# A change to a kernel

A Trainium2 kernel in Tile for eight cores. Each change is traced through the code before it is run; then its result is given, and at the end why.

## The inputs

From the reference program:

~~~python
kernel_name = 'mk_seq_preln_d1_jaxref_r8_6dc7f8'
~~~

The reference program's inputs, by name, type and shape, before any split over the cores:

~~~text
L0_attn_x: bfloat16 [32, 256, 128]
L0_attn_conv_w: bfloat16 [3, 128]
L0_attn_W_bc: bfloat16 [128, 32]
L0_attn_b_bc: bfloat16 [32]
L0_attn_W_dt: bfloat16 [128, 8]
L0_attn_b_dt: bfloat16 [8]
L0_attn_W_dtp: bfloat16 [8, 128]
L0_attn_b_dtp: bfloat16 [128]
L0_attn_A_log: bfloat16 [128, 16]
L0_attn_Dcoeff: bfloat16 [128]
L0_ffn_ln1_g: bfloat16 [128]
L0_ffn_ln1_b: bfloat16 [128]
L0_ffn_w1: bfloat16 [512, 128]
L0_ffn_b1: bfloat16 [512]
L0_ffn_ln2_g: bfloat16 [512]
L0_ffn_ln2_b: bfloat16 [512]
L0_ffn_w2: bfloat16 [128, 512]
L0_ffn_b2: bfloat16 [128]
~~~

## The kernel

This version passes the check below.

~~~python
from concourse import mybir
import concourse.bass as bass
from concourse.masks import make_identity
F32 = mybir.dt.float32
BF = mybir.dt.bfloat16
AF = mybir.ActivationFunctionType
ALU = mybir.AluOpType
EPS = 1e-5
NS = 16
NU = 32
NA = 24
def input_shard_spec():
    return {"L0_attn_x": (("core_a", "core_b", "hbm"), None, None)}
def kernel(tc, ins, outs):
    with tc.manual_schedule():
        _body(tc, ins, outs)
def _body(tc, ins, outs):
    nc = tc.nc
    V, S, P, PE = nc.vector, nc.scalar, nc.gpsimd, nc.tensor
    out = outs[0]
    I = {k.replace("L0_attn_", "").replace("L0_ffn_", "f_"): (v[:] if len(v.shape) == 1 else v) for k, v in ins.items()}
    x = I["x"]
    with tc.sbuf_pool(name="cst", bufs=1) as cst, \
            tc.sbuf_pool(name="hp", bufs=8) as hp, \
            tc.psum_pool(name="pb", bufs=3) as pb, \
            tc.psum_pool(name="pacc", bufs=2) as pacc, \
            tc.psum_pool(name="pm", bufs=3) as pm:
        def T(shape, dt, name):
            return cst.tile(shape, dt, name=name)
        def M(shape, dt, name):
            return pm.tile(shape, dt, name=name, tag="m")
        def row(name):
            return I[name].unsqueeze(0)
        xs = T([128, 4, 2, 128], BF, "xs")
        xv = x.rearrange("b (p j) d -> p b j d", j=2)
        erc = T([3, 128], BF, "erc")
        er2 = T([2, 128], BF, "er2")
        w1 = T([128, 4, 128], BF, "w1")
        w2 = T([128, 4, 128], BF, "w2")
        wdt = T([128, 8], BF, "wdt")
        wdtp = T([8, 128], BF, "wdtp")
        bdt = T([8, 1], BF, "bdt")
        wbc = T([128, 32], BF, "wbc")
        bbr = T([128, 32], BF, "bbr")
        bcc = T([16, 1], BF, "bcc")
        alog = T([128, 16], BF, "alog")
        lr = T([10, 128], BF, "lr")
        b1z = T([128, 4, 128], BF, "b1z")
        b2r = T([128, 128], BF, "b2r")
        D_ = nc.sync.dma_start
        D_(out=xs[:, 0:2], in_=xv[:, 0:2])
        S.dma_start(out=erc[:], in_=I["conv_w"][:, :])
        S.preload_act_table_set("sqrt_and_others")
        D_(out=wdt[:], in_=I["W_dt"][:, :])
        D_(out=wdtp[:], in_=I["W_dtp"][:, :])
        D_(out=bdt[:], in_=I["b_dt"].unsqueeze(1))
        D_(out=er2[0:1, :], in_=row("b_dtp"))
        D_(out=er2[1:2, :], in_=row("Dcoeff"))
        D_(out=wbc[:], in_=I["W_bc"][:, :])
        D_(out=xs[:, 2:4], in_=xv[:, 2:4])
        D_(out=bbr[:], in_=row("b_bc").to_broadcast([128, 32]))
        D_(out=bcc[:], in_=I["b_bc"][16:32].unsqueeze(1))
        D_(out=w1[:], in_=I["f_w1"].rearrange("(k p) d -> p k d", p=128))
        D_(out=w2[:].rearrange("p k d -> p (k d)"), in_=I["f_w2"][:, :])
        ident = T([128, 128], BF, "ident")
        make_identity(nc, ident[:])
        eps = T([128, 1], F32, "eps")
        P.memset(eps[:], EPS)
        P.dma_start(out=alog[:], in_=I["A_log"][:, :])
        xhT = T([128, 4, 258], BF, "xhT")
        P.memset(xhT[:, :, 0:1], 0.0)
        P.memset(xhT[:, :, 257:258], 0.0)
        av = T([128, NA, 2, 256], F32, "av")
        P.memset(av[:, :, :, 0:1], 0.0)
        nhalf = T([128, 4], F32, "nhalf")
        P.memset(nhalf[:], -0.5)
        ebase = T([128, 16], F32, "ebase")
        P.memset(ebase[:], 2.718281828459045)
        m32 = T([128, 32], BF, "m32")
        m32b = T([128, 32], BF, "m32b")
        P.tensor_tensor(out=m32[:], in0=ident[:, 0:32], in1=ident[:, 32:64], op=ALU.add)
        P.tensor_tensor(out=m32b[:], in0=ident[:, 64:96], in1=ident[:, 96:128], op=ALU.add)
        P.tensor_tensor(out=m32[:], in0=m32[:], in1=m32b[:], op=ALU.add)
        mask = T([128, 32, 16], BF, "mask")
        nident = T([128, 128], BF, "nident")
        ones = T([128, 512], BF, "ones")
        onf = T([128, 128], F32, "onf")
        xT = T([128, 8, 4, 128], BF, "xT")
        V.memset(xT[:, 0:4], 0.0)
        xh = T([128, 8, 128], BF, "xh")
        st = T([128, 8, 6], F32, "st")
        mv = T([128, 8, 2], F32, "mv")
        rs = T([128, 8], F32, "rs")
        u = T([128, 4, 256], BF, "u")
        dt = T([128, 4, 256], BF, "dt")
        bt = T([128, 8, 16], BF, "bt")
        D = T([128, 8, 32, 16], BF, "D")
        cT = T([16, 4, 256], BF, "cT")
        cb = [T([128, 16, 2, 256], BF, f"cb{h}") for h in range(2)]
        ec = T([128, 3], F32, "ec")
        ec2 = T([128, 2], F32, "ec2")
        dg = T([128, 4, 128], BF, "dg")
        wdtT = T([8, 128], BF, "wdtT")
        wc = T([128, 128], BF, "wc")
        bz = T([128, 1], F32, "bz")
        bcf = T([16, 1], F32, "bcf")
        An = T([128, 16], F32, "An")
        xsg = xs[:].rearrange("p b j d -> p (b j) d")
        def bn(gs):
            for g in gs:
                V.bn_stats(out=st[:, g], in_=xsg[:, g])
            for g in gs:
                V.bn_aggr(out=mv[:, g], in_=st[:, g])
        def apply(g, e):
            e.tensor_scalar(out=xh[:, g], in0=xsg[:, g], scalar1=mv[:, g, 0:1], scalar2=rs[:, g:g + 1],
                            op0=ALU.subtract, op1=ALU.mult)
        def trx(pt, g):
            PE.transpose(pt, xh[:, g], ident[:])
        def evx(b, pt, e):
            (e.tensor_copy if e is V else e.copy)(
                out=xhT[:, b, 1:257].rearrange("d (p j) -> d j p", j=2), in_=pt)
        def conv(pcv, b, nb=1):
            for k in range(3):
                PE.matmul(pcv, lhsT=dg[:, k], rhs=xhT[:, b:b + nb, k:k + 256], start=(k == 0), stop=(k == 2))
        def tj(ap, j):
            return ap.rearrange("d (p j) -> d j p", j=2)[:, j]
        def bmm(h):
            pbt = M([128, 4, 16], F32, f"pbt{h}")
            for g in range(4):
                PE.matmul(pbt[:, g], lhsT=tj(u[:, 2 * h + g // 2], g % 2), rhs=wbc[:, 0:16], start=True, stop=True)
            V.tensor_tensor(out=bt[:, 4 * h:4 * h + 4], in0=pbt[:],
                            in1=bbr[:, 0:16].unsqueeze(1).to_broadcast([128, 4, 16]), op=ALU.add)
        def mkD(h, n0, n1):
            w = n1 - n0
            V.tensor_tensor(out=D[:, 4 * h:4 * h + 4, :, n0:n1],
                            in0=bt[:, 4 * h:4 * h + 4, n0:n1].unsqueeze(2).to_broadcast([128, 4, 32, w]),
                            in1=mask[:, :, n0:n1].unsqueeze(1).to_broadcast([128, 4, 32, w]), op=ALU.mult)
        def cmm(h, e):
            pct = M([128, 512], F32, f"pct{h}")
            PE.matmul(pct[0:16, :], lhsT=wbc[:, 16:32], rhs=u[:, 2 * h:2 * h + 2].rearrange("d b t -> d (b t)"),
                      start=True, stop=True)
            o = cT[:, 2 * h:2 * h + 2].rearrange("n b t -> n (b t)")
            if e is V:
                V.tensor_scalar(out=o, in0=pct[0:16, :], scalar1=bcf[:], scalar2=None, op0=ALU.add)
            else:
                S.activation(out=o, in_=pct[0:16, :], func=AF.Identity, bias=bcf[:])
            for n in range(NS):
                D_(out=cb[h][:, n].rearrange("p b t -> p (b t)"),
                   in_=cT[n:n + 1, 2 * h:2 * h + 2].rearrange("n b t -> n (b t)").unsqueeze(1).to_broadcast([1, 128, 512]))
        def dtT(pd, b):
            for j in range(2):
                PE.transpose(pd[:, j], tj(dt[:, b], j), ident[:])
        def mulx(pd, g0, ng):
            for s in range(4):
                p = slice(32 * s, 32 * s + 32)
                V.tensor_tensor(out=xT[p, g0:g0 + ng, s], in0=pd[p], in1=xh[p, g0:g0 + ng], op=ALU.mult)
        accs = []
        def acc_init(h):
            acc = accs[h]
            PE.matmul(acc[:], lhsT=ident[:], rhs=xs[:, 2 * h:2 * h + 2], start=True, stop=False, skip_group_check=True)
            for g in range(4):
                PE.matmul(acc[:, g // 2, g % 2], lhsT=tj(xhT[:, 2 * h + g // 2, 1:257], g % 2),
                          rhs=dg[:, 3], start=False, stop=False, skip_group_check=True)
        def prod_a01(k):
            S.activation(out=av[:, k, :, 1:256], in_=dt[:, 0:2, 1:256], func=AF.Exp, scale=An[:, k:k + 1])
        def prod_a23(n):
            i, sg = divmod(n, 2)
            S.activation(out=av[:, i:17 + i:16, sg, 1:256], in_=dt[:, 2:4, 1:256], func=AF.Exp,
                         scale=An[:, n:n + 1])
        def prod_a(m):
            prod_a01(m) if m < 16 else prod_a23(m - 16)
        def slot(k):
            return k if k < 16 else (k - 16 if k < 24 else k - 8)
        warm = pb.tile([128, 512], F32, name="warm", tag="b")
        def dummy(n, wt=None):
            for _ in range(n):
                PE.matmul((warm if wt is None else wt)[:], lhsT=xT[:, 0, 0], rhs=xT[:, 0], start=True, stop=True)
        dummy(4)
        pe_ = M([128, 512], BF, "pe_")
        PE.transpose(pe_[:, 0:3], erc[:], ident[0:3, 0:3])
        S.copy(out=ec[:], in_=pe_[:, 0:3])
        pw_ = M([128, 512], BF, "pw_")
        PE.transpose(pw_[0:8, 0:128], wdt[:], ident[:])
        dummy(3)
        for b in range(2):
            sl = slice(2 * b, 2 * b + 2)
            bn([2 * b, 2 * b + 1])
            S.activation(out=rs[:, sl], in_=mv[:, sl, 1], func=AF.Sqrt, bias=eps[:])
        S.copy(out=wdtT[:], in_=pw_[0:8, 0:128])
        S.preload_act_table_set("silu_and_others")
        V.reciprocal(out=rs[:, 0:2], in_=rs[:, 0:2])
        P.tensor_copy(out=mask[:], in_=m32[:].unsqueeze(2).to_broadcast([128, 32, 16]))
        P.tensor_tensor(out=An[:], in0=ebase[:], in1=alog[:], op=ALU.pow)
        P.tensor_scalar(out=An[:], in0=An[:], scalar1=-1.0, scalar2=None, op0=ALU.mult)
        pts = [pb.tile([128, 2, 128], BF, name=f"pt{b}", tag="b") for b in range(2)]
        pcvs = [M([128, 1, 256], F32, f"pcv0{b}") for b in range(2)]
        pc_ = pb.tile([128, 512], F32, name="pc_", tag="b")
        for b in range(2):
            if b:
                V.reciprocal(out=rs[:, 2:4], in_=rs[:, 2:4])
            for j in range(2):
                apply(2 * b + j, V)
                trx(pts[b][:, j], 2 * b + j)
            if b == 0:
                for k in range(3):
                    V.tensor_scalar(out=dg[:, k], in0=ident[:], scalar1=ec[:, k:k + 1], scalar2=None, op0=ALU.mult)
        PE.matmul(pc_[:, 0:128], lhsT=wdtT[:], rhs=wdtp[:], start=True, stop=True)
        PE.matmul(pc_[:, 128:129], lhsT=wdtp[:], rhs=bdt[:], start=True, stop=True)
        S.copy(out=wc[:], in_=pc_[:, 0:128])
        for b in range(2):
            evx(b, pts[b][:], V)
            conv(pcvs[b][:], b)
        for b in range(2):
            S.activation(out=u[:, b], in_=pcvs[b][:, 0], func=AF.Silu)
        S.preload_act_table_set("softplus")
        bn(range(4, 8))
        V.tensor_scalar(out=rs[:, 4:8], in0=mv[:, 4:8, 1], scalar1=EPS, scalar2=None, op0=ALU.add)
        PE.transpose(pw_[:, 128:130], er2[:], ident[0:2, 0:2])
        V.tensor_copy(out=ec2[:], in_=pw_[:, 128:130])
        V.tensor_tensor(out=bz[:], in0=pc_[:, 128:129], in1=ec2[:, 0:1], op=ALU.add)
        V.tensor_copy(out=bcf[:], in_=bcc[:])
        P.tensor_scalar(out=dg[:, 3], in0=ident[:], scalar1=ec2[:, 1:2], scalar2=None, op0=ALU.mult)
        pzs = [pacc.tile([128, 256], F32, name=f"pz0{b}", tag="acc") for b in range(2)]
        for b in range(2):
            PE.matmul(pzs[b][:], lhsT=wc[:], rhs=u[:, b], start=True, stop=True)
        bmm(0)
        mkD(0, 0, 8)
        cmm(0, V)
        for b in range(2):
            S.activation(out=dt[:, b], in_=pzs[b][:], func=AF.Softplus, bias=bz[:])
        S.preload_act_table_set("exp_and_others")
        for b in range(2):
            pd = pb.tile([128, 2, 128], BF, name=f"pd{b}", tag="b")
            dtT(pd, b)
            mulx(pd, 2 * b, 2)
        P.tensor_tensor(out=rs[:, 4:8], in0=rs[:, 4:8], in1=nhalf[:], op=ALU.pow)
        for g in range(4, 8):
            apply(g, P)
        P.memset(ones[:], 1.0)
        P.memset(onf[:], 1.0 / 65536.0)
        P.memset(xT[:, 4:8], 0.0)
        P.memset(b1z[:], 0.0)
        P.tensor_scalar(out=nident[:], in0=ident[:], scalar1=-1.0, scalar2=None, op0=ALU.mult)
        accs.extend(pacc.tile([128, 2, 2, 128], F32, name=f"acc{h}", tag="acc") for h in range(2))
        acc_init(0)
        def segs(k):
            if k < 16:
                return [(0, k), (1, k)]
            b, i = divmod(k - 16, 8)
            return [(2 + b, 2 * i), (2 + b, 2 * i + 1)]
        bps = {}
        def prod_b(k):
            bb = pb.tile([128, 2, 4, 32, 2], F32, name=f"b{k}", tag="b")
            for i, (b, n) in enumerate(segs(k)):
                for j in range(2):
                    for s in range(4):
                        PE.matmul(bb[:, i, s, :, j], lhsT=xT[:, 2 * b + j, s], rhs=D[:, 2 * b + j, :, n],
                                  start=True, stop=True)
            bps[k] = bb
        def scan(k):
            hh = hp.tile([128, 2, 256], BF, name=f"h{k}", tag="h")
            V.tensor_tensor_scan(out=hh[:].rearrange("p b t -> p (b t)"),
                                 data0=av[:, slot(k)].rearrange("p b t -> p (b t)"),
                                 data1=bps.pop(k)[:].rearrange("p b s c j -> p (b s c j)"),
                                 initial=0.0, op0=ALU.mult, op1=ALU.add)
            return hh
        def cmult(k, hh, e):
            ch = hp.tile([128, 2, 256], BF, name=f"ch{k}", tag="ch")
            if k < 16:
                c = cb[0][:, k]
            else:
                b, i = divmod(k - 16, 8)
                c = cb[1][:, 2 * i:2 * i + 2, b]
            e.tensor_tensor(out=ch[:], in0=hh[:], in1=c, op=ALU.mult)
            return ch
        def ysum(k, ch):
            for i, (b, n) in enumerate(segs(k)):
                for j in range(2):
                    PE.matmul(accs[b // 2][:, b % 2, j], lhsT=tj(ch[:, i], j),
                              rhs=ident[:], start=False, stop=(n == NS - 1), skip_group_check=True)
        wsum = T([128, 2], F32, "wsum")
        wabs = T([128, 512], BF, "wabs")
        alp = T([128, 2], F32, "alp")
        ia = T([128, 4], F32, "ia")
        thr = T([128, 2, 2], F32, "thr")
        gt = [T([128, 4, 128], BF, f"gt{i}") for i in range(2)]
        lt = [T([128, 4, 128], BF, f"lt{i}") for i in range(2)]
        lc = T([128, 10], F32, "lc")
        gb = T([128, 2], F32, "gb")
        w1T = T([128, 4, 128], BF, "w1T")
        t2T = T([128, 4, 128], BF, "t2T")
        w2g = T([128, 4, 128], BF, "w2g")
        w2c = T([128, 4, 128], BF, "w2c")
        lb = T([128, 4, 128], BF, "lb")
        wm = T([128, 128], BF, "wm")
        bc = T([128, 128], F32, "bc")
        ws = [w1, w2]
        def late_loads():
            D_(out=lr[0:1, :], in_=row("f_ln1_g"))
            D_(out=lr[1:2, :], in_=row("f_ln1_b"))
            D_(out=lr[2:6, :], in_=I["f_ln2_g"].rearrange("(k p) -> k p", p=128))
            D_(out=lr[6:10, :], in_=I["f_ln2_b"].rearrange("(k p) -> k p", p=128))
            D_(out=b2r[:], in_=row("f_b2").to_broadcast([128, 128]))
            D_(out=b1z[0:1].rearrange("o k p -> o (k p)"), in_=row("f_b1"))
        def wabs_():
            for i in range(2):
                S.activation(out=wabs[:], in_=ws[i][:].rearrange("p k d -> p (k d)"), func=AF.Abs,
                             accum_out=wsum[:, i:i + 1])
        def wal():
            pa = M([128, 512], F32, "pa")
            PE.matmul(pa[:, 0:2], lhsT=onf[:], rhs=wsum[:], start=True, stop=True)
            V.tensor_scalar(out=alp[:], in0=pa[:, 0:2], scalar1=1e-5, scalar2=None, op0=ALU.max)
            P.tensor_scalar(out=thr[:, 0], in0=alp[:], scalar1=0.5, scalar2=None, op0=ALU.mult)
            P.tensor_scalar(out=thr[:, 1], in0=alp[:], scalar1=-0.5, scalar2=None, op0=ALU.mult)
        def tern(i):
            V.tensor_scalar(out=lt[i][:], in0=ws[i][:], scalar1=thr[:, 1, i:i + 1], scalar2=None, op0=ALU.is_lt)
            V.tensor_scalar(out=gt[i][:], in0=ws[i][:], scalar1=thr[:, 0, i:i + 1], scalar2=None, op0=ALU.is_gt)
        def wtr(i):
            p1 = M([128, 4, 128], F32, f"p1{i}")
            for k in range(4):
                PE.matmul(p1[:, k], lhsT=gt[i][:, k], rhs=ident[:], start=True, stop=False)
                PE.matmul(p1[:, k], lhsT=lt[i][:, k], rhs=nident[:], start=False, stop=True)
            S.copy(out=(w1T if i == 0 else t2T)[:], in_=p1[:])
        def wlc():
            pl = M([128, 512], BF, "pl")
            PE.transpose(pl[:, 0:10], lr[:], ident[0:10, 0:10])
            S.copy(out=lc[:], in_=pl[:, 0:10])
            V.tensor_scalar(out=gb[:], in0=lc[:, 0:2], scalar1=alp[:, 0:1], scalar2=None, op0=ALU.mult)
            P.tensor_scalar(out=gb[:, 0:1], in0=gb[:, 0:1], scalar1=(1.0 + EPS) ** -0.5, scalar2=None, op0=ALU.mult)
            V.reciprocal(out=ia[:, 0:1], in_=alp[:, 1:2])
            P.tensor_scalar(out=ia[:, 1:2], in0=ia[:, 0:1], scalar1=1.0 / 512.0, scalar2=None, op0=ALU.mult)
            P.tensor_tensor(out=ia[:, 2:3], in0=ia[:, 0:1], in1=ia[:, 1:2], op=ALU.mult)
            P.tensor_tensor(out=ia[:, 3:4], in0=ia[:, 0:1], in1=ia[:, 0:1], op=ALU.mult)
            P.tensor_scalar(out=ia[:, 3:4], in0=ia[:, 3:4], scalar1=EPS, scalar2=None, op0=ALU.mult)
        def wg2():
            P.tensor_tensor(out=w2g[:], in0=t2T[:], in1=lc[:, 2:6].unsqueeze(2).to_broadcast([128, 4, 128]), op=ALU.mult)
            P.tensor_copy(out=lb[:], in_=lc[:, 6:10].unsqueeze(2).to_broadcast([128, 4, 128]))
        def wfin():
            pm2 = M([128, 512], F32, "pm2")
            for k in range(4):
                PE.matmul(pm2[:, 0:128], lhsT=ones[:, 0:128], rhs=w2g[:, k], start=(k == 0), stop=(k == 3))
            for k in range(4):
                PE.matmul(pm2[:, 128:256], lhsT=lb[:, k], rhs=t2T[:, k], start=(k == 0), stop=(k == 3))
            S.mul(out=wm[:], in_=pm2[:, 0:128], mul=1.0 / 512.0)
            V.tensor_tensor(out=w2c[:], in0=w2g[:], in1=wm[:].unsqueeze(1).to_broadcast([128, 4, 128]), op=ALU.subtract)
            V.scalar_tensor_tensor(out=bc[:], in0=pm2[:, 128:256], scalar=alp[:, 1:2], in1=b2r[:],
                                   op0=ALU.mult, op1=ALU.add)
        def ffn(b0, b1, last):
            ng = 2 * (b1 - b0)
            W = ng * 128
            acc = accs[b0 // 2][:].rearrange("p b j d -> p (b j) d")
            o4 = 2 * (b0 % 2)
            A = [acc[:, o4 + g] for g in range(ng)]
            tag = f"{b0}"
            s2 = T([128, ng, 6], F32, "s2" + tag)
            m2 = T([128, ng, 2], F32, "m2" + tag)
            r = T([128, ng], F32, "r" + tag)
            nm = T([128, ng], F32, "nm" + tag)
            xn = T([128, ng, 128], BF, "xn" + tag)
            xb = T([128, ng, 128], F32, "xb" + tag)
            x2s = T([128, ng, 128], F32, "x2s" + tag)
            xnT = T([128, W], BF, "xnT" + tag)
            G = T([128, 4, W], BF, "G" + tag)
            G2 = T([128, 4, W], BF, "G2" + tag)
            jk = T([128, 128], BF, "jk" + tag)
            sq = T([128, ng], F32, "sq" + tag)
            mu = T([128, ng], F32, "mu" + tag)
            vv = T([128, ng], F32, "vv" + tag)
            po_s = T([128, ng, 128], F32, "pos" + tag)
            o = T([128, W], BF, "o" + tag)
            def s_stats():
                if not last:
                    for g in range(ng):
                        S.activation(out=x2s[:, g], in_=A[g], func=AF.Identity, accum_out=m2[:, g, 0:1])
                        S.activation(out=jk[:], in_=A[g], func=AF.Square, scale=128.0 ** -0.5, accum_out=m2[:, g, 1:2])
                    P.tensor_scalar(out=m2[:, :, 0], in0=m2[:, :, 0], scalar1=-1.0 / 128.0, scalar2=None, op0=ALU.mult)
                    P.tensor_tensor(out=nm[:], in0=m2[:, :, 0], in1=m2[:, :, 0], op=ALU.mult)
                    P.tensor_tensor(out=r[:], in0=m2[:, :, 1], in1=nm[:], op=ALU.subtract)
                    P.tensor_scalar(out=r[:], in0=r[:], scalar1=0.0, scalar2=EPS * EPS / (1.0 + EPS), op0=ALU.max, op1=ALU.add)
                    P.tensor_tensor(out=r[:], in0=r[:], in1=nhalf[:, 0:ng], op=ALU.pow)
                    P.tensor_tensor(out=nm[:], in0=m2[:, :, 0], in1=r[:], op=ALU.mult)
                    return
                for g in range(ng):
                    V.bn_stats(out=s2[:, g], in_=A[g])
                for g in range(ng):
                    V.bn_aggr(out=m2[:, g], in_=s2[:, g])
                V.tensor_scalar(out=r[:], in0=m2[:, :, 1], scalar1=EPS * EPS / (1.0 + EPS), scalar2=None,
                                op0=ALU.add)
                P.tensor_tensor(out=r[:], in0=r[:], in1=nhalf[:, 0:ng], op=ALU.pow)
            def s_apply():
                for g in range(ng):
                    if last:
                        V.tensor_scalar(out=xn[:, g], in0=A[g], scalar1=m2[:, g, 0:1], scalar2=r[:, g:g + 1],
                                        op0=ALU.subtract, op1=ALU.mult)
                    else:
                        S.activation(out=xn[:, g], in_=x2s[:, g], func=AF.Identity, scale=r[:, g:g + 1], bias=nm[:, g:g + 1])
            def s_tr():
                px = M([128, ng, 128], BF, "px" + tag)
                for g in range(ng):
                    PE.transpose(px[:, g], xn[:, g], ident[:])
                S.activation(out=xnT[:], in_=px[:].rearrange("d g p -> d (g p)"), func=AF.Identity,
                             scale=gb[:, 0:1], bias=gb[:, 1:2])
            def s_xb():
                (V if last else P).tensor_tensor(out=xb[:], in0=acc[:, o4:o4 + ng] if last else x2s[:],
                                in1=bc[:].unsqueeze(1).to_broadcast([128, ng, 128]), op=ALU.add)
            phs = {}
            kb = 512 // W
            def s_bias(c):
                ph = M([128, kb, W], F32, f"ph{tag}{c}")
                for i in range(kb):
                    PE.matmul(ph[:, i], lhsT=b1z[:, c * kb + i], rhs=ones[:, 0:W], start=(i == 0), stop=False,
                              skip_group_check=True)
                phs[c] = ph
            def s_gelu(c):
                if c not in phs:
                    s_bias(c)
                ph = phs[c]
                for i in range(kb):
                    PE.matmul(ph[:, i], lhsT=w1T[:, c * kb + i], rhs=xnT[:], start=False, stop=True,
                              skip_group_check=True)
                S.activation(out=G[:, c * kb:c * kb + kb], in_=ph[:], func=AF.Gelu)
                if last:
                    V.tensor_tensor(out=G2[:, c * kb:c * kb + kb], in0=G[:, c * kb:c * kb + kb],
                                    in1=G[:, c * kb:c * kb + kb], op=ALU.mult)
            box = {}
            def s_g2():
                S.activation(out=G2[:], in_=G[:], func=AF.Square)
            def s_mm2():
                ps = M([128, 2, ng], F32, "ps" + tag)
                po = M([128, ng, 128], F32, "po" + tag)
                for q, gg in enumerate((G, G2)):
                    for g in range(ng):
                        for k in range(4):
                            PE.matmul(ps[:, q, g:g + 1], lhsT=gg[:, k, g * 128:g * 128 + 128], rhs=ones[:, 0:1],
                                      start=(k == 0), stop=(k == 3))
                for g in range(ng):
                    for k in range(4):
                        PE.matmul(po[:, g], lhsT=G[:, k, g * 128:g * 128 + 128], rhs=w2c[:, k],
                                  start=(k == 0), stop=(k == 3))
                S.activation(out=mu[:], in_=ps[:, 0], func=AF.Square, scale=ia[:, 1:2])
                if not last:
                    S.activation(out=sq[:], in_=ps[:, 1], func=AF.Copy, scale=ia[:, 2:3])
                    P.tensor_tensor(out=vv[:], in0=sq[:], in1=mu[:], op=ALU.subtract)
                    P.tensor_scalar(out=vv[:], in0=vv[:], scalar1=0.0, scalar2=ia[:, 3:4], op0=ALU.max, op1=ALU.add)
                    P.tensor_tensor(out=vv[:], in0=vv[:], in1=nhalf[:, 0:ng], op=ALU.pow)
                    box["po"] = po
                    return
                V.scalar_tensor_tensor(out=vv[:], in0=ps[:, 1], scalar=ia[:, 2:3], in1=mu[:],
                                       op0=ALU.mult, op1=ALU.subtract)
                V.tensor_scalar(out=vv[:], in0=vv[:], scalar1=0.0, scalar2=ia[:, 3:4], op0=ALU.max, op1=ALU.add)
                P.tensor_tensor(out=vv[:], in0=vv[:], in1=nhalf[:, 0:ng], op=ALU.pow)
                box["po"] = po
            def s_out(gs=None):
                po = box["po"]
                for g in (range(ng) if gs is None else gs):
                    if last:
                        V.scalar_tensor_tensor(out=o[:, g * 128:g * 128 + 128], in0=po[:, g], scalar=vv[:, g:g + 1],
                                               in1=xb[:, g], op0=ALU.mult, op1=ALU.add)
                    else:
                        S.activation(out=po_s[:, g], in_=po[:, g], func=AF.Copy, scale=vv[:, g:g + 1])
                if not last:
                    P.tensor_tensor(out=o[:], in0=po_s[:].rearrange("p g d -> p (g d)"),
                                    in1=xb[:].rearrange("p g d -> p (g d)"), op=ALU.add)
            every = T([128, 8, W], BF, "every" + tag)
            ov = out.rearrange("(r q) (p j) d -> p r q (j d)", q=4, j=2)
            def s_send():
                with tc.collective(replica_groups=[list(range(8))], shared_outs=[every[:]], sems=1) as cc:
                    (recv,) = cc.sems
                    cc.remote_dma_broadcast_einops(every[:], o[:], remote_sem=recv, repeat="R p f -> S p R f")
                    cc.wait_inc(recv, 16, acquire=[every[:]])
                for b in range(b0, b1):
                    D_(out=ov[:, :, b], in_=every[:, :, (b - b0) * 256:(b - b0) * 256 + 256])
            return dict(stats=s_stats, apply=s_apply, tr=s_tr, xb=s_xb, gelu=s_gelu, bias=s_bias, g2=s_g2, mm2=s_mm2, out=s_out,
                        send=s_send)
        f01 = ffn(0, 2, False)
        f2 = ffn(2, 3, False)
        f3 = ffn(3, 4, True)
        def front23a():
            for b in (2, 3):
                pt = M([128, 2, 128], BF, f"pt{b}")
                for j in range(2):
                    trx(pt[:, j], 2 * b + j)
                evx(b, pt[:], S)
        bx = {}
        def conv23():
            pcv = M([128, 2, 256], F32, "pcv1")
            conv(pcv[:], 2, 2)
            bx["cv"] = pcv
        def front23b():
            S.activation(out=u[:, 2:4], in_=bx["cv"][:], func=AF.Silu)
            S.preload_act_table_set("softplus")
            pz = M([128, 2, 256], F32, "pz1")
            PE.matmul(pz[:], lhsT=wc[:], rhs=u[:, 2:4], start=True, stop=True)
            S.activation(out=dt[:, 2:4], in_=pz[:], func=AF.Softplus, bias=bz[:])
            cmm(1, S)
            acc_init(1)
        def x23():
            pd = M([128, 4, 128], BF, "pd1")
            for b in (2, 3):
                dtT(pd[:, 2 * b - 4:2 * b - 2], b)
            mulx(pd, 4, 4)
        def gelus(f, cs):
            return lambda: [f["gelu"](c) for c in cs]
        sched = {
            0: [lambda: mkD(0, 8, 16), late_loads],
            1: [front23a],
            3: [wabs_, conv23],
            5: [wal],
            6: [lambda: tern(0), front23b],
            7: [lambda: tern(1)],
            9: [lambda: bmm(1), lambda: mkD(1, 0, 8)],
            10: [x23, lambda: wtr(0)],
            11: [lambda: mkD(1, 8, 16), wlc, lambda: wtr(1)],
            12: [wg2],
            15: [wfin],
            18: [f01["stats"], f01["xb"]],
            21: [f01["apply"]],
            22: [f01["tr"]],
            24: [gelus(f01, range(4)), f01["g2"]],
            27: [f2["stats"], f2["xb"]],
            28: [f01["mm2"]],
            29: [f2["apply"], f01["out"], f01["send"]],
            30: [f2["tr"]],
            31: [gelus(f2, range(2)), f2["g2"]],
        }
        def na_target(k):
            if k < 9:
                return min(12, 2 + 2 * k)
            return min(32, 12 + (k - 9) * 3)
        prod_a(0)
        prod_b(0)
        prod_b(1)
        na = 1
        pend = []
        for k in range(NU):
            while na < na_target(k):
                prod_a(na)
                na += 1
            if k + 2 < NU:
                prod_b(k + 2)
            hh = scan(k)
            for f in sched.get(k, []):
                f()
            ch = cmult(k, hh, V if (k in (7, 15, 23, 27) or k >= 30) else P)
            pend.append((k, ch))
            if len(pend) > 3:
                ysum(*pend.pop(0))
        while pend:
            ysum(*pend.pop(0))
        f2["mm2"]()
        f3["stats"]()
        f2["out"]()
        f2["send"]()
        f3["bias"](0)
        f3["bias"](1)
        f3["apply"]()
        f3["tr"]()
        f3["xb"]()
        f3["gelu"](0)
        f3["gelu"](1)
        f3["mm2"]()
        f3["out"]()
        f3["send"]()
~~~

## The check

Each version is built for the chip and then run in the instruction-level simulator with its race detector on. The run must end, and the outputs must be finite and agree with the reference within bounds. A version can fail by a data race, a semaphore race, a deadlock, NaN or inf, wrong values, a read of memory that it has not written, or a refusal by the build. The simulator fills memory that was never written with NaN and refuses most reads of bytes that still belong to an earlier tile. Tile gives a tile its slot at its first write; tiles of one tag take their slots in the order in which the code first writes them, while other ready work may be reordered; a deadlock over slots is found when the kernel is built. The race detector takes semaphore waits and drains, with what follows from them, as order. Queue order serves between TensorE's matmuls and transposes, except in the row-tile case below; on another engine it does not order a compute instruction's write after an earlier compute instruction's read, whatever the distance. It also counts as data races, when nothing orders them, two engines on one PSUM bank and 32-partition quadrant, reads included; two matmuls from different row tiles of one tiling mode into one bank and quadrant; and two Pool instructions in which different Q7 cores both read or both write the same 16 partitions, the cores being counted from each operand's start partition. A wait on an engine's compute instruction covers its earlier compute instructions. Most reads of SBUF or PSUM bytes last written under another tensor's name are refused, padding included.

## Change 1, to the kernel above

~~~diff
--- before.py
+++ after.py
@@ -192,6 +192,11 @@
         P.tensor_copy(out=mask[:], in_=m32[:].unsqueeze(2).to_broadcast([128, 32, 16]))
         P.tensor_tensor(out=An[:], in0=ebase[:], in1=alog[:], op=ALU.pow)
         P.tensor_scalar(out=An[:], in0=An[:], scalar1=-1.0, scalar2=None, op0=ALU.mult)
+        P.memset(ones[:], 1.0)
+        P.memset(onf[:], 1.0 / 65536.0)
+        P.memset(xT[:, 4:8], 0.0)
+        P.memset(b1z[:], 0.0)
+        P.tensor_scalar(out=nident[:], in0=ident[:], scalar1=-1.0, scalar2=None, op0=ALU.mult)
         pts = [pb.tile([128, 2, 128], BF, name=f"pt{b}", tag="b") for b in range(2)]
         pcvs = [M([128, 1, 256], F32, f"pcv0{b}") for b in range(2)]
         pc_ = pb.tile([128, 512], F32, name="pc_", tag="b")
@@ -219,7 +224,6 @@
         V.tensor_copy(out=ec2[:], in_=pw_[:, 128:130])
         V.tensor_tensor(out=bz[:], in0=pc_[:, 128:129], in1=ec2[:, 0:1], op=ALU.add)
         V.tensor_copy(out=bcf[:], in_=bcc[:])
-        P.tensor_scalar(out=dg[:, 3], in0=ident[:], scalar1=ec2[:, 1:2], scalar2=None, op0=ALU.mult)
         pzs = [pacc.tile([128, 256], F32, name=f"pz0{b}", tag="acc") for b in range(2)]
         for b in range(2):
             PE.matmul(pzs[b][:], lhsT=wc[:], rhs=u[:, b], start=True, stop=True)
@@ -236,11 +240,7 @@
         P.tensor_tensor(out=rs[:, 4:8], in0=rs[:, 4:8], in1=nhalf[:], op=ALU.pow)
         for g in range(4, 8):
             apply(g, P)
-        P.memset(ones[:], 1.0)
-        P.memset(onf[:], 1.0 / 65536.0)
-        P.memset(xT[:, 4:8], 0.0)
-        P.memset(b1z[:], 0.0)
-        P.tensor_scalar(out=nident[:], in0=ident[:], scalar1=-1.0, scalar2=None, op0=ALU.mult)
+        P.tensor_scalar(out=dg[:, 3], in0=ident[:], scalar1=ec2[:, 1:2], scalar2=None, op0=ALU.mult)
         accs.extend(pacc.tile([128, 2, 2, 128], F32, name=f"acc{h}", tag="acc") for h in range(2))
         acc_init(0)
         def segs(k):
@@ -310,8 +310,8 @@
             pa = M([128, 512], F32, "pa")
             PE.matmul(pa[:, 0:2], lhsT=onf[:], rhs=wsum[:], start=True, stop=True)
             V.tensor_scalar(out=alp[:], in0=pa[:, 0:2], scalar1=1e-5, scalar2=None, op0=ALU.max)
-            P.tensor_scalar(out=thr[:, 0], in0=alp[:], scalar1=0.5, scalar2=None, op0=ALU.mult)
-            P.tensor_scalar(out=thr[:, 1], in0=alp[:], scalar1=-0.5, scalar2=None, op0=ALU.mult)
+            V.tensor_scalar(out=thr[:, 0], in0=pa[:, 0:2], scalar1=1e-5, scalar2=0.5, op0=ALU.max, op1=ALU.mult)
+            V.tensor_scalar(out=thr[:, 1], in0=pa[:, 0:2], scalar1=1e-5, scalar2=-0.5, op0=ALU.max, op1=ALU.mult)
         def tern(i):
             V.tensor_scalar(out=lt[i][:], in0=ws[i][:], scalar1=thr[:, 1, i:i + 1], scalar2=None, op0=ALU.is_lt)
             V.tensor_scalar(out=gt[i][:], in0=ws[i][:], scalar1=thr[:, 0, i:i + 1], scalar2=None, op0=ALU.is_gt)
@@ -369,17 +369,6 @@
             po_s = T([128, ng, 128], F32, "pos" + tag)
             o = T([128, W], BF, "o" + tag)
             def s_stats():
-                if not last:
-                    for g in range(ng):
-                        S.activation(out=x2s[:, g], in_=A[g], func=AF.Identity, accum_out=m2[:, g, 0:1])
-                        S.activation(out=jk[:], in_=A[g], func=AF.Square, scale=128.0 ** -0.5, accum_out=m2[:, g, 1:2])
-                    P.tensor_scalar(out=m2[:, :, 0], in0=m2[:, :, 0], scalar1=-1.0 / 128.0, scalar2=None, op0=ALU.mult)
-                    P.tensor_tensor(out=nm[:], in0=m2[:, :, 0], in1=m2[:, :, 0], op=ALU.mult)
-                    P.tensor_tensor(out=r[:], in0=m2[:, :, 1], in1=nm[:], op=ALU.subtract)
-                    P.tensor_scalar(out=r[:], in0=r[:], scalar1=0.0, scalar2=EPS * EPS / (1.0 + EPS), op0=ALU.max, op1=ALU.add)
-                    P.tensor_tensor(out=r[:], in0=r[:], in1=nhalf[:, 0:ng], op=ALU.pow)
-                    P.tensor_tensor(out=nm[:], in0=m2[:, :, 0], in1=r[:], op=ALU.mult)
-                    return
                 for g in range(ng):
                     V.bn_stats(out=s2[:, g], in_=A[g])
                 for g in range(ng):
@@ -387,13 +376,17 @@
                 V.tensor_scalar(out=r[:], in0=m2[:, :, 1], scalar1=EPS * EPS / (1.0 + EPS), scalar2=None,
                                 op0=ALU.add)
                 P.tensor_tensor(out=r[:], in0=r[:], in1=nhalf[:, 0:ng], op=ALU.pow)
+                if not last:
+                    P.tensor_tensor(out=nm[:], in0=m2[:, :, 0], in1=r[:], op=ALU.mult)
+                    P.tensor_scalar(out=nm[:], in0=nm[:], scalar1=-1.0, scalar2=None, op0=ALU.mult)
+                    S.copy(out=x2s[:], in_=acc[:, o4:o4 + ng])
             def s_apply():
                 for g in range(ng):
                     if last:
                         V.tensor_scalar(out=xn[:, g], in0=A[g], scalar1=m2[:, g, 0:1], scalar2=r[:, g:g + 1],
                                         op0=ALU.subtract, op1=ALU.mult)
                     else:
-                        S.activation(out=xn[:, g], in_=x2s[:, g], func=AF.Identity, scale=r[:, g:g + 1], bias=nm[:, g:g + 1])
+                        S.activation(out=xn[:, g], in_=A[g], func=AF.Identity, scale=r[:, g:g + 1], bias=nm[:, g:g + 1])
             def s_tr():
                 px = M([128, ng, 128], BF, "px" + tag)
                 for g in range(ng):
@@ -505,20 +498,20 @@
             0: [lambda: mkD(0, 8, 16), late_loads],
             1: [front23a],
             3: [wabs_, conv23],
-            5: [wal],
-            6: [lambda: tern(0), front23b],
-            7: [lambda: tern(1)],
+            6: [wal, front23b],
+            7: [lambda: tern(0)],
+            8: [lambda: tern(1)],
             9: [lambda: bmm(1), lambda: mkD(1, 0, 8)],
             10: [x23, lambda: wtr(0)],
             11: [lambda: mkD(1, 8, 16), wlc, lambda: wtr(1)],
-            12: [wg2],
-            15: [wfin],
-            18: [f01["stats"], f01["xb"]],
-            21: [f01["apply"]],
-            22: [f01["tr"]],
-            24: [gelus(f01, range(4)), f01["g2"]],
-            27: [f2["stats"], f2["xb"]],
-            28: [f01["mm2"]],
+            13: [wg2],
+            17: [f01["stats"]],
+            18: [f01["xb"], wfin],
+            20: [f01["apply"]],
+            21: [f01["tr"]],
+            23: [gelus(f01, range(4)), f01["g2"]],
+            27: [f01["mm2"], f2["stats"]],
+            28: [f2["xb"]],
             29: [f2["apply"], f01["out"], f01["send"]],
             30: [f2["tr"]],
             31: [gelus(f2, range(2)), f2["g2"]],
@@ -526,7 +519,8 @@
         def na_target(k):
             if k < 9:
                 return min(12, 2 + 2 * k)
-            return min(32, 12 + (k - 9) * 3)
+            return min(28, 12 + (k - 9) * 2) if k < 18 else 32
+        DVE_C = (4, 8, 12, 15, 18, 20, 23, 26, 30, 31)
         prod_a(0)
         prod_b(0)
         prod_b(1)
@@ -541,9 +535,9 @@
             hh = scan(k)
             for f in sched.get(k, []):
                 f()
-            ch = cmult(k, hh, V if (k in (7, 15, 23, 27) or k >= 30) else P)
+            ch = cmult(k, hh, V if k in DVE_C else P)
             pend.append((k, ch))
-            if len(pend) > 3:
+            while len(pend) > (0 if k in (15, 23, 31) else 5):
                 ysum(*pend.pop(0))
         while pend:
             ysum(*pend.pop(0))
~~~

### Trace

1. Hunks in diff order.
 - (a) `ones`, `onf`, `xT[:, 4:8]`, `b1z` and `nident` writes on Pool move up, to just after `An`.
 - (b) The Pool write of `dg[:, 3]` moves down, to after `apply(g, P)` and before `acc_init(0)`.
 - (c) `wal`: `thr[:, 0]` and `thr[:, 1]` now come from `pa` on Vector.
 - (d) `s_stats`: batches 0 to 2 use `bn_stats`/`bn_aggr` into `s2`, `m2`, then `r` on Vector and Pool, `nm` on Pool and `x2s` by `S.copy`.
 - (e) `s_apply`: the input is `A[g]` (PSUM) in place of `x2s`.
 - (f) `sched`: new positions for `wal`, `tern`, `wg2`, `wfin`, `f01` and `f2` parts.
 - (g) `na_target` is slower from k = 9, and `DVE_C` replaces the old set.
 - (h) `pend`: up to 5 held, drained to 0 at k = 15, 23, 31.

2. Hunk (a): does any earlier access of those tensors clash? `dummy` reads `xT[:, 0, 0]` and `xT[:, 0]`, written by `V.memset(xT[:, 0:4], 0.0)`, so groups 4 to 7 are separate bytes. `b1z[0:1]` is loaded by DMA in `late_loads` at k = 0, after the memset in code order, so the row is not overwritten with zeros. `onf` is read in `wal`, and `nident` in `wtr`, both later. `nident` reads `ident`, written by `make_identity` near the top. All these Pool operands start at partition 0, so each Q7 core keeps its own 16 partitions, as the Trainium skill's GPSIMD page assigns them.

3. Hunk (b): who reads `dg[:, 3]` first? `acc_init(0)` has `rhs=dg[:, 3]` and follows the moved line. Its scalar `ec2[:, 1:2]` is written by `V.tensor_copy(out=ec2[:], in_=pw_[:, 128:130])`, earlier. `conv` reads only `dg[:, 0]` to `dg[:, 2]`. The order in the code stands.

4. Hunk (c): operands are `pa[:, 0:2]` in PSUM, two immediates, and output `thr[:, 0]` of shape [128, 2] in SBUF. Vector may read PSUM, with one tensor input from it. The value is max(pa, 1e-5) times 0.5 or -0.5, the same as before. `alp` is still written for `gb`, `ia` and `bc`. `wabs_` at k = 3 precedes `wal` at k = 6.

5. Hunk (d): `m2[:, g]` holds mean and variance. `r` is (variance + constant) to the power -0.5 and `nm` is minus mean times `r`. `s2` is written before `bn_aggr` reads it. `x2s` is written by `S.copy(out=x2s[:], in_=acc[:, o4:o4 + ng])`, shapes [128, ng, 128] on both sides. Could Vector and Scalar meet on the bank of `acc`? Accesses of one tensor's bank by two engines are serialized by Tile's bank tracking, so they take turns.

6. Hunk (e): `A[g]` times `r` plus `nm` gives the normalised value. For `f01` the acc tile is 0, for `f2` it is the first half of acc tile 1. Batch 3 sums still go into the other half of that bank while `f2` runs at k = 27 to 29; they use disjoint columns and `start=False`, so batch 2's values stay.

7. Hunk (h): are the sums complete when the statistics are taken? At k = 15 the bound is 0, so `ysum(15)` is written in trip 15, and `f01["stats"]` at k = 17 follows. At k = 23 the list is emptied again, and `f2["stats"]` at 27 follows the last batch 2 segment. In a middle trip, k = 8, the list reaches 6, then pops one; live `ch` tiles are at most 6 against `bufs=8`. No slot cycle appears there.

8. Hunk (g), counted: `na_target` gives 12 at k = 8 and 9, 14 at 10, 16 at 11, 18 at 12, 26 at 16, 28 at 17, 32 from 18. Scan 15 needs m = 15, made at k = 11. Scan 16 uses slot 0, filled by n = 0 and 1, m = 16 and 17, made at k = 12; scan 0 had read slot 0 long before. Scan 23 needs m up to 31, made at k = 18. Slots 16 to 23 for k of 24 and more are `k - 8`, filled by the same calls. Every scan has its `av` rows.

9. Hunk (f), PSUM tag "m", three slots. At k = 6: `pcv1` from k = 3, then `pa`, `pz1`, `pct1`; `pa` is last read by `wal`, and `pcv1` by the Silu of `front23b`. At 18 `pm2`, at 21 `px0`, at 23 four `ph0` tiles in turn, at 27 `ps0` and `po0`, with `po0` read out at 29. At 30 `px2` follows. No trip holds more than three at once.

10. Hunk (f), producers against consumers. `tern(0)` at 7 and `tern(1)` at 8 precede `wtr` at 10 and 11. `wg2` at 13 follows `wtr(1)` and `wlc` at 11. `w2c`, from `wfin` at 18, is first read by `f01["mm2"]` at 27. `gb` from `wlc` is read by `f01["tr"]` at 21. What else does `wfin` produce? Its last line is `V.scalar_tensor_tensor(out=bc[:], in0=pm2[:, 128:256], scalar=alp[:, 1:2], in1=b2r[:], ...)`.

11. Who reads `bc`? `s_xb`: `in1=bc[:].unsqueeze(1).to_broadcast([128, ng, 128])`. The new list is `18: [f01["xb"], wfin]`, and `for f in sched.get(k, []): f()` runs it left to right. Thus the Pool add of `f01["xb"]` is traced first, and the only write of `bc` comes after it. The former version had `wfin` at 15 and `xb` at 18.

12. Could some earlier write of `bc` exist? `bc = T([128, 128], F32, "bc")` only declares it, with no memset, DMA or copy. `bcc`, `bcf` and `cb` are other tensors. `f2["xb"]` and `f3["xb"]` come later and would be served. Dependency tracking follows code order, so it can only put `wfin`'s write after this read; it cannot make the read wait for a later producer. Trip 18 is unconditional, so on every schedule the add reads 128 floats per partition of a tile that has no write and, as slots are given at the first write, no slot yet.

13. Weighing. The other hunks close on the printed lines. The certain fault is the Pool read of `bc` in `f01["xb"]` before `wfin`. The expected failure is a refused read of memory that was never written. If it were let through, NaN in `xb0` would reach the output, but that stands behind the refusal. How a read of a tile without a slot is reported is not printed; the unwritten read is its plain description.

Verdict before the run: it reads memory that it has not written, or goes out of bounds (chance of passing: 3 in 100).

### Result

The version read memory that it had not written, or went out of bounds.

~~~text
concourse.bass_interp.WorkerFailure: Worker process crashed during simulation: 1 (exit code 1), 2 (exit code 1), 3 (exit code 1), 4 (exit code 1), 5 (exit code 1), 6 (exit code 1), 7 (exit code 1), 8 (exit code 1)
Worker 1 raised RuntimeError: Attempt to read data for sbuf tensor bc_342 (id: 70) accessed memory that's uninitialized
(The other workers' errors are in this exception's `raised`, and on stderr.)
~~~

## Trying a fix

Steps 10 to 12 found this fault. The uninitialized sbuf tensor `bc_342` (id 70) is `bc`, read on worker 1 by the `f01["xb"]` add; all eight workers crashed. The repair must put `wfin`'s write of `bc` before that add, and swapping the two entries within trip 18 keeps both in that trip.

~~~diff
--- before.py
+++ after.py
@@ -507,5 +507,5 @@
             13: [wg2],
             17: [f01["stats"]],
-            18: [f01["xb"], wfin],
+            18: [wfin, f01["xb"]],
             20: [f01["apply"]],
             21: [f01["tr"]],
~~~

The write of `bc` is now traced before its first reader, so the Pool add waits for it. `x2s` comes from trip 17 and `w2g` from trip 13, so neither helper lacks an input. The new wait runs Pool, Vector, TensorE `pm2`; `pm2` depends on no later Pool work, and tag "m" gains no tile, so no cycle is seen. A fault hidden behind the early crash, in the PSUM reads of `acc` or the longer `pend`, is the remaining risk, and a small one. Chance of passing: 91 in 100.

The patched version passed the check.

The run confirms that emitting `wfin` before `f01["xb"]` removes the unwritten read and that no later fault fails the check; the patched version was not run on a chip. This cures the fault and keeps both entries in trip 18. Only `wfin` is new to that trip: `f01["xb"]` stood at 18 before the change. The add needs `bc`, so the swap gives up no overlap that was correct. Moving `f01["xb"]` to trip 19 would also order them. The other hunks passed only together.

## Why change 1 failed

The deciding rule, that bytes must be written before they are read, comes from the check. The order comes from the code: the loop over `sched` emits a trip's entries left to right, and a read can depend only on writes emitted before it. In the first kernel, `wfin` at 15 ahead of `f01["xb"]` at 18 protected the read.

A chip would be harmed too (not run): the add would put whatever those SBUF bytes held into `xb0`, which `s_out` adds into the output of batches 0 and 1.

The trace in hindsight. The real cause was reached, in steps 10 to 12, and the patched version bears it out.

Step 6 is false: "Batch 3 sums still go into the other half of that bank while `f2` runs at k = 27 to 29". The list is emptied at k = 23. Trips 24 to 28 leave five entries, which the test against 5 does not pop. The first batch 3 sum, `ysum(24)`, is emitted in trip 29 after `f2["apply"]`, so none lies between `f2["stats"]` and `f2["apply"]`.

The counts in steps 7 and 8 hold when recomputed. Step 13 left open how the read would be reported; the message settles that as uninitialized memory. The trace named no second fault, and the run of the patched version showed none.

To carry over. When a change moves entries in a schedule of closures, list every tensor each moved closure writes, not only its main product, and check that each read that needs the new value is emitted later, in a later trip or further on in the same trip's list.
